# A change to a kernel

A Trainium2 kernel in raw Bass. Each change is traced through the code before it is run; then its result is given, and at the end why.

## The inputs

From the reference program:

~~~python
kernel_name = 'mk_decoder_postln_d1_seqx_r8_68d850'
~~~

The reference program's inputs, by name, type and shape:

~~~text
x: float32 [64, 64, 128]
ctx_768: float32 [64, 64, 96]
L0_attn_g1: float32 [128]
L0_attn_Wq: float32 [1024, 128]
L0_attn_Wkv: float32 [128, 128]
L0_attn_Wout: float32 [128, 1024]
L0_attn_g2: float32 [128]
L0_xattn_Wq: float32 [128, 1024]
L0_xattn_Wk: float32 [96, 1024]
L0_xattn_Wv: float32 [96, 1024]
L0_xattn_Wo: float32 [1024, 128]
L0_xattn_bo: float32 [128]
L0_ffn_Wr: float32 [8, 128]
L0_ffn_br: float32 [8]
L0_ffn_Wl1: float32 [8, 128, 512]
L0_ffn_bl1: float32 [8, 512]
L0_ffn_Wl2: float32 [8, 256, 128]
L0_ffn_bl2: float32 [8, 128]
L0_ffn_biases_N: float32 [8]
~~~

## The kernel

This version passes the check below. Parts that the changes do not touch are left out, as marked.

~~~python
from contextlib import ExitStack
import concourse.bass as bass
from concourse import mybir
F32 = mybir.dt.float32
F32R = mybir.dt.float32r
BF16 = mybir.dt.bfloat16
U32 = mybir.dt.uint32
ALU = mybir.AluOpType
ACT = mybir.ActivationFunctionType
AX = mybir.AxisListType
P = 128
D = 128
SEQ = 64
PB = P // SEQ
HEADS = 16
DH = 64
NBLK = HEADS * DH // P
HBLK = NBLK // 2
EPS = 1e-5
FUTURE = -32768.0
def later(t, n):
    return t >= n if isinstance(t, int) else True
def decoder(nc, x, ctxT, g1, wqT, wkvT, woutT, g2, xwq, xwk, xwvT, xwo, bo, wrT, br, wl1, bl1, wl2, bl2, bN, out, xbuf, zbuf):
    TOK = x.shape[0]
    T = TOK // P
# ... lines 26 to 32 left out
    W = NBLK * P
    HW = W // 2
# ... lines 35 to 41 left out
    ROW = D + 2
# ... lines 43 to 45 left out
    NVO = HEADS * D // HW
    HVO = HEADS // NVO
    ctx = ExitStack()
    with ctx:
        def sb(name, shape, dt=F32):
            return ctx.enter_context(nc.sbuf_tensor(name, shape, dt))
        def sem(name):
            return ctx.enter_context(nc.semaphore(name))
        bank = [ctx.enter_context(nc.psum_tensor(f"bank{i}", [P, 512], F32)) for i in range(8)]
        ident = sb("ident", [P, P])
        ident_b = sb("ident_b", [P, P], BF16)
        causal = sb("causal", [P, HEADS // 2, SEQ], BF16)
# ... lines 58 to 61 left out
        caps = sb("caps", [P, HEADS + 1])
        g1_sb = sb("g1_sb", [P, 1])
        g2_sb = sb("g2_sb", [P, D])
        bo_sb = sb("bo_sb", [P, D])
# ... lines 66 to 68 left out
        wq_hi, wq_lo = sb("wq_hi", [P, W], F32R), sb("wq_lo", [P, W], F32R)
        wkv_sb = sb("wkv_sb", [P, 2 * DH])
        arena = sb("arena", [P, 4 * W + DH])
        wout_sb = arena[:, 0:W].rearrange("p (a d) -> p a d", a=NBLK)
        qn = arena[:, W:2 * W]
        OT = arena[:, 2 * W:3 * W].rearrange("p (a q) -> p a q", a=NBLK)
        wide = arena[:, 3 * W:4 * W + DH]
        xwq_hi, xwk_hi = sb("xwq_hi", [P, W], F32R), sb("xwk_hi", [CD, W], F32R)
        xwq_lo, xwk_lo = sb("xwq_lo", [P, W], F32R), sb("xwk_lo", [CD, W], F32R)
        early = sb("early", [P, 2 * W])
        xwvT_sb = early[:, 0:NBLK * CD].rearrange("p (a c) -> p a c", a=NBLK)
        xwo_sb = early[:, W:2 * W].rearrange("p (a d) -> p a d", a=NBLK)
        sg = early[:, W:W + W // 2].rearrange("p (b h) -> p b h", b=2)
        vo_hi, vo_lo = sb("vo_hi", [CD, NVO, HW], F32R), sb("vo_lo", [CD, NVO, HW], F32R)
# ... lines 83 to 86 left out
        wl2_sb = sb("wl2_sb", [P, NE, NH, D])
        b2_sb = early[0:3, 0:W]
        b2_up = early[0:3, W:W + W // 2].bitcast(BF16)
        b2_part = sb("b2_part", [3, NE, D], BF16)
        part = sb("part", [3, 3])
        X = sb("X", [P, T, D])
# ... lines 93 to 96 left out
        xn = sb("xn", [P, 2, D])
        xs = sb("xs", [P, 2, D])
        yS = sb("yS", [P, D])
        yg = sb("yg", [P, D])
        vS = sb("vS", [P, 2, DH])
        xT = sb("xT", [P, 2, P])
        xT_hi, xT_lo = sb("xT_hi", [P, 2, P], F32R), sb("xT_lo", [P, 2, P], F32R)
        ssq = sb("ssq", [P, HEADS + 1])
        rq = sb("rq", [P, HEADS + 1])
# ... lines 106 to 111 stand in the diff
        PT = sb("PT", [P, W])
        L = sb("L", [P, HEADS])
        rL = sb("rL", [P, 2, HEADS])
        mx = sb("mx", [P, HEADS])
        st2 = sb("st2", [P, 6])
        mv2 = sb("mv2", [P, 2])
        ve2 = sb("ve2", [P, 1])
        rs2 = sb("rs2", [P, 1])
        r1 = sb("r1", [P, D])
        r2 = sb("r2", [P, D])
# ... lines 122 to 143 left out
        before = sb("before", [P, G + 1, NE], BF16)
# ... lines 145 to 169 left out
        pastB = PR[:, 0, 0:(J - J_A) * (NE - 1)].rearrange("p (j e) -> p j e", j=J - J_A)
        over = xn[:, :, :].rearrange("p a d -> p (a d)").rearrange("p (e t) -> p e t", e=NE)
        til_to = yS[:, 0:NE * NE].rearrange("p (a e) -> p a e", a=NE)
        xin = KBD[:, :, :, :, :].rearrange("p a b c d -> p (a b c d)")[:, 0:XB * ROW]\
            .rearrange("p (b d) -> p b d", b=XB)
        yb = PT[:, :].rearrange("p (b d) -> p b d", b=YB)
        gT = stage[:, :].rearrange("p (b h) -> p b h", b=2)
        VBD_z = VBD[:, :, :, :, :].rearrange("p a b c d -> p (a b c d)")
        z_pair = [v.rearrange("p (t k d) -> p t k d", t=2 * GT, k=K2) for v in (
            VBD_z[:, 0:2 * W], VBD_z[:, 2 * W:4 * W], PR[:, :, :].rearrange("p a w -> p (a w)"),
            QT[:, :, :, :].rearrange("p a b c -> p (a b c)"))]
# ... lines 181 to 192 left out
        for c in range(2):
            slices.append((wqT[:, c * HW:(c + 1) * HW], P, wq_hi[:, c * HW:(c + 1) * HW], wq_lo[:, c * HW:(c + 1) * HW]))
        for src, rows, hi, lo in ((xwq, P, xwq_hi, xwq_lo), (xwk, CD, xwk_hi, xwk_lo)):
            for c in range(2):
                cs = slice(c * HW, (c + 1) * HW)
                slices.append((src[:, cs], rows, hi[:, cs], lo[:, cs]))
        SELF_SPLITS, CROSS_SPLITS, ALL_SPLITS = 2, 6, len(slices)
        def staging(n):
# ... lines 201 to 207 stand in the diff
            "k", "kbd0", "kbd1", "kbd2", "kbd3", "u", "u0", "u1", "u2", "u3", "s", "max", "sub", "exp", "norm", "sum",
            "pT_ps", "pT", "y", "r", "rb", "z1", "zrstd", "x2")}
        f = {n: sem("f_" + n) for n in (
            "ids", "xg", "T_ps", "T", "sc_ps", "sc", "scored", "sh", "ex", "top", "picks", "picked", "before", "pos", "where",
            "slot_f", "slot", "pex", "gates", "gate", "b2", "sent0", "sent1", "tableA", "tableB")}
        hs = {n: sem("h_" + n) for n in (
            "x0", "x1", "x2", "x3", "w0", "w1", "w2", "w3", "T1", "xT", "L1", "b1_now", "silu", "gT",
            "L2", "y", "yb", "put0", "put1", "put2", "put3", "put4", "put5", "put6", "put7", "b1")}
        o = {n: sem("o_" + n) for n in (
            "z0", "z1", "z2", "z3", "z4", "z5", "z6", "z7", "sum", "stats", "mean", "var", "rstd", "nb", "yo", "out")}
# ... lines 218 to 274 left out
        def of_tile(fn, i, q, back):
            t = i - back
            if isinstance(t, int) and not 0 <= t < J:
# ... lines 278 to 282 left out
        def pool_copy(dst, src):
            one = ones[:, :]
            if len(src.shape) == 3:
                one = one.unsqueeze(2)
            return nc.gpsimd.tensor_tensor(dst, src, one.broadcast_to(list(src.shape)), ALU.mult)
# ... lines 288 to 290 left out
        def b_k(copy, eng, t, c):
# ... lines 292 to 294 left out
            for h in range(2):
                r = slice(h * DH, (h + 1) * DH)
                copy(KBD[r, :, :, 2 * c:2 * c + 2, r].rearrange("d p s a k -> d (p s) a k"),
                     bank[CHUNK_BANK[c]][r, :].rearrange("d (a s k) -> d s a k", a=2, k=SEQ))\
                    .then_inc(b[f"kbd{c}"], 1)
# ... lines 300 to 311 left out
        def stage_of(fn, i, p, back):
            t = i - back
            if isinstance(t, int) and not 0 <= t < T:
                return
            fn(t, (p - back) % 2)
        @block.sync
        def _(sp):
# ... lines 319 to 323 left out
            for n, (src, rows, _, _) in enumerate(slices):
# ... lines 325 to 327 left out
                if n == 1:
                    sp.dma_start(wout_sb[:, :, :], woutT).then_inc(w_out, 16)
# ... lines 330 to 332 left out
            sp.dma_start(xbuf.rearrange("(p a) d -> p a d", p=P),
                         blank[:, :].bitcast(F32).unsqueeze(1).broadcast_to([P, xbuf.shape[0] // P, ROW])).then_inc(w_ids, 16)
# ... lines 335 to 372 left out
        def _(pool):
# ... lines 374 to 376 left out
            nc.gpsimd.memset(ident[:, :], 1.0).then_inc(consts, 1)
            nc.gpsimd.memset(ones[:, :], 1.0)
            nc.gpsimd.memset(ident_b[:, :], 1.0)
            nc.gpsimd.memset(causal[:, :, :], 0.0).then_inc(consts, 1)
            nc.gpsimd.memset(mhalf[:, :], -0.5).then_inc(consts, 1)
            nc.gpsimd.memset(euler[:, :], 2.718281828459045).then_inc(consts, 1)
            nc.gpsimd.memset(caps[:, 0:HEADS], 16.0e12).then_inc(consts, 1)
            nc.gpsimd.memset(caps[:, HEADS:HEADS + 1], 1.0e12).then_inc(consts, 1)
# ... lines 385 to 396 left out
            pool.wait_ge(consts, 8 + PB)
# ... lines 398 to 405 left out
            nc.gpsimd.memset(blank[:, D:D + 1], NOWHERE).then_inc(consts, 1)
# ... lines 407 to 424 left out
            def norms(t, p):
                pool.wait_ge(a["ssq"], t + 1)
                if later(t, 1):
                    pool.wait_ge(a["cap"], t)
                nc.gpsimd.tensor_tensor(rq[:, :], ssq[:, :], mhalf[:, 0:HEADS + 1], ALU.pow).then_inc(a["pow"], 1)
            def weights(t, p):
                pool.wait_ge(a["sum"], 2 * t + 2)
                v = PR[:, p, :].rearrange("q (h k) -> q h k", k=SEQ)
                nc.gpsimd.tensor_tensor(v, v, rL[:, p, :].unsqueeze(2).broadcast_to([P, HEADS, SEQ]), ALU.mult)\
                  .then_inc(a["norm"], 1)
# ... lines 435 to 446 left out
            def body(i, p):
                if isinstance(i, int) and i == T - 1:
# ... lines 449 to 456 left out
            def b_weights(t, p):
                pool.wait_ge(b["sum"], 2 * t + 2)
                v = PR[:, p, :].rearrange("q (h k) -> q h k", k=SEQ)
                nc.gpsimd.tensor_tensor(v, v, rL[:, p, :].unsqueeze(2).broadcast_to([P, HEADS, SEQ]), ALU.mult)\
                  .then_inc(b["norm"], 1)
# ... lines 462 to 491 left out
            def route_ids(g):
# ... lines 493 to 496 left out
                nc.gpsimd.iota(xg[:, :, :, D:D + 1].bitcast(U32), pattern=[[1, K2], [K2, GT], [0, 1]],
# ... lines 498 to 511 left out
            def put(t, q):
                pool.wait_ge(hs["yb"], t + 1)
                at = bass.IndirectOffsetOnAxis(ap=xin[:, t % XB, D:D + 1].bitcast(U32), axis=0)
# ... lines 515 to 529 left out
        def _(act):
            def x_T(t, p):
                act.wait_ge(a["xT_ps"], t + 1)
                if later(t, 2):
                    act.wait_ge(a["q"], 2 * (t - 1))
                    act.wait_ge(a["xlo"], t - 1)
                nc.scalar.activation(xT[:, p, :], bank[0][:, 0:P], ACT.Copy, scale=g1_sb[:, 0:1]).then_inc(a["xT"], 1)
                act.wait_ge(a["xT"], t + 1)
                nc.scalar.activation(xT_hi[:, p, :], xT[:, p, :], ACT.Copy).then_inc(a["xhi"], 1)
            def vo_round(c):
# ... lines 540 to 574 stand in the diff
                    act.wait_ge(a["o"], 2 * t)
                v = PT[:, :].rearrange("k (s a q) -> k s a q", s=PB, a=NBLK)
                act.wait_ge(a["pT_ps"], 2 * t + c + 1)
                nc.scalar.activation(v[:, :, c * HBLK:(c + 1) * HBLK, :],
                                     bank[4 + c][:, :].rearrange("k (a s q) -> k s a q", a=HBLK, s=PB),
                                     ACT.Copy).then_inc(a["pT"], 1)
            def o_T(t, p, s):
                if later(t, 1):
# ... lines 583 to 589 stand in the diff
                if later(t, 1):
                    act.wait_ge(a["yn"], t)
                nc.scalar.activation(yS[:, :], bank[0][:, 0:D], ACT.Copy).then_inc(a["yS"], 1)
            act.dma_start(xwvT_sb[:, :, :], xwvT).then_inc(w_vo, 16)
            act.dma_start(xwo_sb[:, :, :], xwo).then_inc(w_vo, 16)
            act.dma_start(cT[:, :, :], ctxT[:, 0:2 * P].rearrange("c (a t) -> c a t", a=2)).then_inc(b["ctx"], 16)
            act.wait_ge(w_in, 32)
            act.wait_ge(zeroed, 1)
            def body(i, p):
                if isinstance(i, int) and i == 0:
                    x_T(0, 0)
# ... lines 601 to 610 stand in the diff
                if isinstance(i, int) and i == 0:
                    for c in range(NVO):
                        vo_round(c)
            pipeline(act, body, A_FIRST, T - 1)
            def x_hi(t, p):
                act.wait_ge(b["xT_ps"], t - p + 2)
                if later(t, 2):
                    act.wait_ge(b["q"], 2 * (t - p))
                nc.scalar.activation(xT_hi[:, p, :], bank[x_bank(t)][:, p * P:(p + 1) * P], ACT.Copy)\
                  .then_inc(b["xhi"], 1)
            def c_hi(t, p):
# ... lines 622 to 624 left out
                nc.scalar.activation(cT_hi[:, p, :], cT[:, p, :], ACT.Copy).then_inc(b["chi"], 1)
# ... lines 626 to 630 left out
            def b_q(t, c):
# ... lines 632 to 634 left out
                nc.scalar.activation(QT[:, :, 2 * c:2 * c + 2, :],
                                     bank[CHUNK_BANK[c]][:, :].rearrange("d (a p q) -> d p a q", a=2, p=2),
                                     ACT.Copy).then_inc(b["qT"], 1)
            def b_exp(t, p, c):
                act.wait_ge(b["sub"], 2 * t + c + 1)
                v = PR[:, p, c * HW:(c + 1) * HW]
                nc.scalar.activation(v, v, ACT.Exp, scale=DH ** -0.5).then_inc(b["exp"], 1)
            def b_pT(t, p):
                if later(t, 1):
                    act.wait_ge(b["y"], t)
                for c in range(2):
                    act.wait_ge(b["pT_ps"], 2 * t + c + 1)
                    nc.scalar.activation(PT[:, c * HW:(c + 1) * HW], bank[4 + c][:, :], ACT.Copy)\
                      .then_inc(b["pT"], 1)
            def cross(i, p):
# ... lines 650 to 682 left out
                if isinstance(i, int) and i == 0:
# ... lines 684 to 693 left out
            def route_rows(g):
# ... lines 695 to 697 left out
                for k in range(K2):
                    nc.scalar.activation(xg[:, k, :, 0:D], X[:, g * GT:(g + 1) * GT, :], ACT.Copy).then_inc(f["xg"], 1)
            def route_T(g):
# ... lines 701 to 703 left out
                nc.scalar.activation(fT[:, :, :].rearrange("d a t -> d (a t)"), bank[T_bank(g)][:, :], ACT.Copy)\
                  .then_inc(f["T"], 1)
            def route_exp(g):
# ... lines 707 to 709 left out
                nc.scalar.activation(ex[:, :, :], sh[:, :, :], ACT.Exp).then_inc(f["ex"], 1)
# ... lines 711 to 713 left out
            act.wait_ge(b["zero"], 1)
            def x_copy(t, q):
# ... lines 716 to 718 left out
                nc.scalar.activation(xT[:, q % 2, :], bank[0][:, 0:P], ACT.Copy).then_inc(hs["xT"], 1)
# ... lines 720 to 728 left out
            def y_out(t, q):
# ... lines 730 to 732 left out
                nc.scalar.activation(yb[:, t % YB, :], bank[6 + q % 2][:, 0:D], ACT.Copy, scale=xin[:, t % XB, D + 1:ROW])\
# ... lines 734 to 745 left out
            for g in range(G):
                act.wait_ge(o["nb"], g + 1)
                for tt in range(GT):
                    m = nc.scalar.activation(X[:, g * GT + tt, :], bank[SUM_BANK[g]][:, tt * D:(tt + 1) * D], ACT.Identity,
                                             bias=fnb[:, g, tt:tt + 1], scale=frs[:, g, tt:tt + 1])
                m.then_inc(o["yo"], 1)
        @block.vector
# ... lines 753 to 761 stand in the diff
                V.tensor_copy(hi, staging(n)).then_inc(split, 1)
                dve.wait_ge(split, 2 * n + 1)
                V.tensor_tensor(lo, staging(n), hi.bitcast(F32), ALU.subtract).then_inc(split, 1)
            def vo_split(c):
                dve.wait_ge(b["vo_hi"], c + 1)
                V.tensor_tensor(vo_lo[:, c, :], bank[4 + c][0:CD, :], vo_hi[:, c, :].bitcast(F32), ALU.subtract)\
                 .then_inc(b["vo_lo"], 1)
# ... lines 769 to 774 left out
            def ln_b(t, p):
# ... lines 776 to 778 left out
                V.tensor_scalar(xn[:, p, :], X[:, bass.ds(t, 1), :].rearrange("q a d -> q (a d)"), mv[:, p, 0:1],
                                rs[:, p, :], ALU.subtract, ALU.mult).then_inc(a["xn"], 1)
            def x_lo(t, p):
                dve.wait_ge(a["xhi"], t + 1)
                V.tensor_tensor(xT_lo[:, p, :], xT[:, p, :], xT_hi[:, p, :].bitcast(F32), ALU.subtract)\
                  .then_inc(a["xlo"], 1)
            def sums(t, p):
                dve.wait_ge(a["sq"], 3 * (t + 1))
                if later(t, 1):
                    dve.wait_ge(a["pow"], t)
                V.tensor_reduce(ssq[:, :], wide[:, :].rearrange("q (h d) -> q h d", d=DH), AX.X, ALU.add)\
                 .then_inc(a["ssq"], 1)
            def normalise(t, p):
                dve.wait_ge(a["pow"], t + 1)
                if later(t, 1):
# ... lines 794 to 804 stand in the diff
                    hs = slice(c * HEADS // 2, (c + 1) * HEADS // 2)
                    V.tensor_tensor(qn[:, c * HW:(c + 1) * HW].rearrange("q (h d) -> q h d", d=DH),
# ... lines 807 to 812 stand in the diff
                    dve.wait_ge(a["o"], 2 * (t - 1))
                for s in range(PB):
                    for h in range(2):
                        v = V.tensor_copy(VBD[h * DH:(h + 1) * DH, p, s, 0, h * DH:(h + 1) * DH],
                                          vS[s * SEQ:(s + 1) * SEQ, p, :])
                v.then_inc(a["v"], 1)
            def softmax(t, p):
                dve.wait_ge(a["exp"], 2 * (t + 1))
                v = PR[:, p, :].rearrange("q (h k) -> q h k", k=SEQ)
                V.tensor_reduce(L[:, :], v, AX.X, ALU.add).then_inc(a["sum"], 1)
                dve.wait_ge(a["sum"], 2 * t + 1)
                V.reciprocal(rL[:, p, :], L[:, :]).then_inc(a["sum"], 1)
            def tail_a(t, p):
                dve.wait_ge(a["yS"], t + 1)
                V.bn_stats(st2[:, :], yS[:, :]).then_inc(a["y1"], 1)
# ... lines 828 to 831 left out
                V.scalar_tensor_tensor(out=yg[:, :], in0=yS[:, :], scalar=mv2[:, 0:1], in1=g2_sb[:, :],
                                       op0=ALU.subtract, op1=ALU.mult).then_inc(a["yn"], 1)
            def tail_b(t, p):
# ... lines 835 to 838 left out
                V.scalar_tensor_tensor(out=r1[:, :], in0=yg[:, :], scalar=rs2[:, :],
                                       in1=X[:, bass.ds(t, 1), :].rearrange("q a d -> q (a d)"),
                                       op0=ALU.mult, op1=ALU.add).then_inc(a["yr"], 1)
# ... lines 842 to 847 left out
            def tail_c(t, p):
                dve.wait_ge(a["zrstd"], t + 1)
                V.tensor_scalar(X[:, bass.ds(t, 1), :].rearrange("q a d -> q (a d)"), r1[:, :], mv3[:, 0:1],
                                rs3[:, :], ALU.subtract, ALU.mult).then_inc(a["x1"], 1)
# ... lines 852 to 857 left out
            def body(i, p):
                if isinstance(i, int) and i == 0:
                    x_lo(0, 0)
                if isinstance(i, int) and i == 3:
                    dve.wait_ge(x_rest, 16)
                    dve.wait_ge(w_out, 32)
                stage_of(ln_a, i, p, -1)
                stage_of(sums, i, p, 0)
                stage_of(tail_b, i, p, 4)
                stage_of(ln_b, i, p, -1)
                if isinstance(i, int) and 2 <= 2 * i + 1 < ALL_SPLITS:
# ... lines 869 to 876 stand in the diff
                    for c in range(NVO):
                        vo_split(c)
                if isinstance(i, int) and 2 * i + 2 < ALL_SPLITS:
                    split_slice(2 * i + 2)
            pipeline(dve, body, A_FIRST, T - 1)
            def x_lo2(t, p):
                dve.wait_ge(b["xhi"], t - p + 2)
# ... lines 884 to 893 left out
            def b_max(t, p, c):
                dve.wait_ge(b["s"], 2 * t + c + 1)
                v = bank[6][:, :].rearrange("q (h k) -> q h k", k=SEQ)
                V.tensor_reduce(mx[:, 0:HEADS // 2], v, AX.X, ALU.max).then_inc(b["max"], 1)
                dve.wait_ge(b["max"], 2 * t + c + 1)
                if later(t, 2):
                    dve.wait_ge(b["pT_ps"], 2 * (t - 1))
                V.tensor_tensor(PR[:, p, c * HW:(c + 1) * HW].rearrange("q (h k) -> q h k", k=SEQ), v,
                                mx[:, 0:HEADS // 2].unsqueeze(2).broadcast_to([P, HEADS // 2, SEQ]), ALU.subtract)\
                 .then_inc(b["sub"], 1)
            def b_sum(t, p):
                dve.wait_ge(b["exp"], 2 * (t + 1))
                V.tensor_reduce(L[:, :], PR[:, p, :].rearrange("q (h k) -> q h k", k=SEQ), AX.X, ALU.add)\
                 .then_inc(b["sum"], 1)
                dve.wait_ge(b["sum"], 2 * t + 1)
                V.reciprocal(rL[:, p, :], L[:, :]).then_inc(b["sum"], 1)
            def b_tail_a(t, p, bk=1):
                dve.wait_ge(b["y"], t + 1)
                V.tensor_tensor(r1[:, :], bank[bk][:, 0:D], X[:, bass.ds(t, 1), :].rearrange("q a d -> q (a d)"),
# ... lines 913 to 921 left out
            def b_tail_b(t, p):
                dve.wait_ge(b["zrstd"], t + 1)
                V.tensor_scalar(X[:, bass.ds(t, 1), :].rearrange("q a d -> q (a d)"), r2[:, :], mv3[:, 0:1],
                                rs3[:, :], ALU.subtract, ALU.mult).then_inc(b["x2"], 1)
            dve.wait_ge(w_cross, 16)
            def cross(i, p):
                if i == 1:
                    dve.wait_ge(a["pT_ps"], 2 * T)
                    dve.wait_ge(a["norm"], T)
# ... lines 931 to 974 left out
            V.tensor_scalar(before[:, 0, :], eoff[:, :], 1.0 / P, None, ALU.mult).then_inc(f["before"], 1)
            V.tensor_tensor(upto[:, :, :], iota8[:, :].unsqueeze(2).broadcast_to([P, NE, NE]),
                            iota8[:, :].unsqueeze(1).broadcast_to([P, NE, NE]), ALU.is_ge)
            def split_b2(n):
# ... lines 979 to 982 left out
                if n == 1:
                    dve.wait_ge(f["b2"], 1)
                    V.tensor_scalar(out_of, b2_up[:, :], part[:, 0:1], None, ALU.mult).then_inc(f["b2"], 1)
# ... lines 986 to 1000 left out
            def score_add(g):
# ... lines 1002 to 1005 left out
                V.tensor_tensor(sc[:, :, :], bank[score_bank(g)][:, 0:GT * NE].rearrange("p (a b) -> p a b", a=GT),
                                br_sb[:, :].unsqueeze(1).broadcast_to(shape), ALU.add).then_inc(f["sc"], 1)
# ... lines 1008 to 1044 left out
                V.tensor_tensor(before[:, g + 1, :], before[:, g, :], here[:, :], ALU.add).then_inc(f["before"], 1)
            def where_sum(g):
# ... lines 1047 to 1054 left out
                V.tensor_tensor(where[:, :, :, :], pick[:, :, :, :],
                                bank[place_bank(g)][:, GT * NE:2 * GT * NE].rearrange("p (a b) -> p a b", a=GT)
                                .unsqueeze(1).broadcast_to(shape), ALU.mult).then_inc(f["where"], 1)
# ... lines 1058 to 1082 left out
            def table_a_tiles():
                dve.wait_ge(f["tableA"], 1)
                V.tensor_tensor(over[:, :, :], n_tok[:, :].unsqueeze(2).broadcast_to([P, NE, T]),
                                steps_up[:, :].unsqueeze(1).broadcast_to([P, NE, T]), ALU.is_ge).then_inc(f["tableA"], 1)
# ... lines 1087 to 1091 left out
                V.tensor_tensor(til_to[:, :, :], n_rem[:, :].unsqueeze(1).broadcast_to([P, NE, NE]), upto[:, :, :],
                                ALU.mult).then_inc(f["tableA"], 1)
                dve.wait_ge(f["tableA"], 5)
                V.tensor_reduce(til_end[:, :], til_to[:, :, :], AX.X, ALU.add).then_inc(f["tableA"], 1)
            def table_a_done():
# ... lines 1097 to 1103 left out
                V.tensor_scalar(jump[:, :], n_rem[:, :], -float(P), float(CAP), ALU.mult, ALU.add).then_inc(f["tableA"], 1)
            def table_a_rows():
# ... lines 1106 to 1109 left out
                V.tensor_tensor(pastA[:, :, :], til_end[:, 0:NE - 1].unsqueeze(1).broadcast_to(shape),
                                tile_no[:, 0:n].unsqueeze(2).broadcast_to(shape), ALU.is_le).then_inc(f["tableA"], 1)
# ... lines 1112 to 1114 left out
                V.tensor_tensor(pastA[:, :, :], pastA[:, :, :], jump[:, 0:NE - 1].unsqueeze(1).broadcast_to(shape),
                                ALU.mult).then_inc(f["tableA"], 1)
# ... lines 1117 to 1120 left out
                V.scalar_tensor_tensor(out=row_f[:, tiles], in0=tile_no[:, 0:n], scalar=float(P), in1=row_f[:, tiles],
                                       op0=ALU.mult, op1=ALU.add).then_inc(f["tableA"], 1)
                dve.wait_ge(f["tableA"], 14)
                V.tensor_copy(row_tab[:, tiles], row_f[:, tiles]).then_inc(f["tableA"], 1)
            def table_b_tiles():
                dve.wait_ge(f["tableB"], 1)
                V.tensor_tensor(over[:, :, :], n_tok[:, :].unsqueeze(2).broadcast_to([P, NE, T]),
                                steps[:, :].unsqueeze(1).broadcast_to([P, NE, T]), ALU.is_gt).then_inc(f["tableB"], 1)
# ... lines 1129 to 1133 left out
            def table_b_ends():
                dve.wait_ge(f["tableB"], 4)
                V.tensor_tensor(til_to[:, :, :], n_rem[:, :].unsqueeze(1).broadcast_to([P, NE, NE]), upto[:, :, :],
                                ALU.mult).then_inc(f["tableB"], 1)
                dve.wait_ge(f["tableB"], 5)
                V.tensor_reduce(til_end[:, :], til_to[:, :, :], AX.X, ALU.add).then_inc(f["tableB"], 1)
            def table_b_jumps():
# ... lines 1141 to 1145 left out
                V.tensor_scalar(jump[:, :], jump[:, :], float(P), float(CAP), ALU.mult, ALU.add).then_inc(f["tableB"], 1)
            def table_b_rows():
# ... lines 1148 to 1151 left out
                V.tensor_tensor(pastB[:, :, :], til_end[:, 0:NE - 1].unsqueeze(1).broadcast_to(shape),
                                tile_no[:, 0:n].unsqueeze(2).broadcast_to(shape), ALU.is_le).then_inc(f["tableB"], 1)
            def table_b_sums():
# ... lines 1155 to 1160 left out
                V.tensor_tensor(pastB[:, :, :], pastB[:, :, :], jump[:, 0:NE - 1].unsqueeze(1).broadcast_to(shape),
                                ALU.mult).then_inc(f["tableB"], 1)
            def table_b_out():
                tiles = slice(J_A, J)
# ... lines 1165 to 1169 left out
                V.tensor_scalar(til_end[:, 0:1], n_done[:, 0:1], float(P), None, ALU.mult)
                V.scalar_tensor_tensor(out=row_f[:, tiles], in0=tile_no[:, 0:n], scalar=float(P), in1=row_f[:, tiles],
                                       op0=ALU.mult, op1=ALU.add).then_inc(f["tableB"], 1)
# ... lines 1173 to 1184 left out
            def gates(t, q):
# ... lines 1186 to 1189 left out
                for c in range(NH):
                    m = V.scalar_tensor_tensor(out=gT[:, q % 2, c * P:(c + 1) * P],
                                               in0=bank[2 + q % 2][:, (NH + c) * P:(NH + c + 1) * P],
                                               scalar=b1_now[:, q % 2, NH + c:NH + c + 1],
                                               in1=sg[:, q % 2, c * P:(c + 1) * P], op0=ALU.add, op1=ALU.mult)
# ... lines 1195 to 1226 left out
            def out_stats(g):
                dve.wait_ge(o["sum"], g + 1)
                for tt in range(GT):
                    m = V.bn_stats(fst[:, g, tt, :], bank[SUM_BANK[g]][:, tt * D:(tt + 1) * D])
# ... lines 1231 to 1237 left out
            def out_shift(g):
                dve.wait_ge(o["rstd"], g + 1)
                V.scalar_tensor_tensor(out=fnb[:, g, :], in0=fmv[:, g, :, 0], scalar=-1.0, in1=frs[:, g, :],
                                       op0=ALU.mult, op1=ALU.mult).then_inc(o["nb"], 1)
# ... lines 1242 to 1245 left out
            out_shift(G - 1)
        @block.tensor
        def _(pe):
            M = nc.tensor.matmul
            def three(out_, l_hi, l_lo, r_hi, r_lo):
                M(out_, l_hi, r_lo, start=True, stop=False)
                M(out_, l_lo, r_hi, start=False, stop=False)
                return M(out_, l_hi, r_hi, start=False, stop=True)
            def x_T(t, p):
# ... lines 1255 to 1304 stand in the diff
                    pe.wait_ge(a["qT"], 2 * T)
                else:
                    pe.wait_ge(a["qT"], 2 * (t + 1) + c + 1)
                for k in range(HBLK):
                    blk = c * HBLK + k
                    m = nc.tensor.transpose(bank[4 + c][:, k * P:(k + 1) * P], PR[:, p, blk * P:(blk + 1) * P],
                                            ident[:, :])
                m.then_inc(a["pT_ps"], 1)
# ... lines 1313 to 1331 stand in the diff
            pe.wait_ge(consts, 11)
            def vo_product():
                pe.wait_ge(w_vo, 32)
                for c in range(NVO):
                    r = slice(c // 2 * DH, (c // 2 + 1) * DH)
                    for k in range(HVO):
                        blk = c % 2 * HVO + k
                        m = M(bank[4 + c][0:CD, k * D:(k + 1) * D], xwvT_sb[r, blk, :], xwo_sb[r, blk, :],
                              start=True, stop=True)
                    m.then_inc(b["vo"], 1)
            def body(i, p):
                if isinstance(i, int) and i == 0:
# ... lines 1344 to 1346 left out
                    pe.wait_ge(zeroed, 1)
                if isinstance(i, int) and i == 3:
                    pe.wait_ge(w_out, 32)
                stage_of(qkv, i, p, 0)
                if isinstance(i, int) and i == 0:
                    vo_product()
                if isinstance(i, int) and i == 1:
# ... lines 1354 to 1364 stand in the diff
            def bx_T(t, p):
                pe.wait_ge(b["xs"], t + 1)
                if p == 0 and later(t, 1):
                    pe.wait_ge(b["kbd3"], t)
                if isinstance(t, int) and t == 2:
                    pe.wait_ge(a["yS"], T)
                nc.tensor.transpose(bank[x_bank(t)][:, p * P:(p + 1) * P], xs[:, p, :], ident[:, :])\
                  .then_inc(b["xT_ps"], 1)
            def pair_product(t, c, hi, lo, r_hi, r_lo):
                for k in range(2):
                    s = slice((2 * c + k) * P, (2 * c + k + 1) * P)
# ... lines 1376 to 1383 left out
            def b_k(t, c):
                pe.wait_ge(b["clo"], t + 2)
                pe.wait_ge(b["qT"], 2 * t + c + 1)
                pair_product(t, c, xwk_hi, xwk_lo, cT_hi, cT_lo).then_inc(b["k"], 1)
            def b_uv(t, p, c):
                if p:
                    pe.wait_ge(b[f"u{c}"], t)
                else:
                    pe.wait_ge(b[f"kbd{c}"], t + 2)
                    if c == 3:
                        pe.wait_ge(b["xlo"], T if isinstance(t, int) and t + 2 >= T else t + 4)
                three(bank[CHUNK_BANK[c]][:, :], cT_hi[:, p, :], cT_lo[:, p, :], vo_hi[:, c, :], vo_lo[:, c, :])\
                    .then_inc(b["u"], 1)
            def b_s(t, p, c):
                pe.wait_ge(b["qT"], 2 * (t - p) + 2 * c + 2)
                for n in (2 * c, 2 * c + 1):
                    pe.wait_ge(b[f"kbd{n}"], t - p + 2)
                if later(t, 1) or c:
                    pe.wait_ge(b["sub"], 2 * t + c)
                for k in range(HBLK):
                    for s in range(PB):
                        m = M(bank[6][s * SEQ:(s + 1) * SEQ, k * P:(k + 1) * P],
                              QT[:, p, c * HBLK + k, s * SEQ:(s + 1) * SEQ], KBD[:, p, s, c * HBLK + k, :],
                              start=True, stop=True)
                m.then_inc(b["s"], 1)
            def b_pT(t, p):
                pe.wait_ge(b["norm"], t + 1)
                for c in range(2):
                    if later(t, 1):
                        pe.wait_ge(b["pT"], 2 * t)
                    for k in range(HBLK):
                        blk = c * HBLK + k
                        m = nc.tensor.transpose(bank[4 + c][:, k * P:(k + 1) * P], PR[:, p, blk * P:(blk + 1) * P],
                                                ident[:, :])
                    m.then_inc(b["pT_ps"], 1)
            def b_y(t, p, bk=1):
                pe.wait_ge(b["pT"], 2 * (t + 1))
# ... lines 1421 to 1424 left out
                for k in range(NBLK):
                    for s in range(PB):
                        m = M(bank[bk][s * SEQ:(s + 1) * SEQ, 0:D], PT[:, k * P + s * SEQ:k * P + (s + 1) * SEQ],
                              VBD[:, p, s, k, :], start=(k == 0), stop=(k == NBLK - 1))
                m.then_inc(b["y"], 1)
            def route_T(g):
# ... lines 1431 to 1433 left out
                for tt in range(GT):
                    m = nc.tensor.transpose(bank[T_bank(g)][:, tt * P:(tt + 1) * P], X[:, GT * g + tt, :], ident[:, :])
                m.then_inc(f["T_ps"], 1)
            def route_scores(g):
# ... lines 1438 to 1440 left out
                for tt in range(GT):
                    m = M(bank[score_bank(g)][:, tt * NE:(tt + 1) * NE], fT[:, tt, :], wr_sb[:, :], start=True, stop=True)
                m.then_inc(f["sc_ps"], 1)
            def route_places(g):
# ... lines 1445 to 1447 left out
                if g in (G_A - 1, G - 1):
                    pe.wait_ge(f["before"], g + 2)
                    M(bank[place_bank(g)][:, 2 * GT * NE:2 * GT * NE + NE], ones_b[:, :], before[:, g + 1, :],
                      start=True, stop=True)
                M(at, tri_b[:, :], picked[:, :, :], start=True, stop=False)
                for tt in range(GT - 1):
                    M(at[:, tt + 1:GT, :], ones_b[:, :], picked[:, tt:tt + 1, :].broadcast_to([P, GT - 1 - tt, NE]),
                      start=False, stop=False)
                M(at, ones_b[:, :], before[:, g, :].unsqueeze(1).broadcast_to([P, GT, NE]), start=False, stop=True)\
# ... lines 1457 to 1501 left out
            pe.wait_ge(a["kn"], T)
# ... lines 1503 to 1505 left out
            pe.wait_ge(a["oT"], 2 * (T - 1))
            pe.wait_ge(a["exp"], 2 * T)
            pe.wait_ge(split, 2 * CROSS_SPLITS)
            pe.wait_ge(b["zero"], 1)
            def x_T_slot(t, q):
# ... lines 1511 to 1513 left out
                if later(t, 1):
                    pe.wait_ge(hs["xT"], t)
                nc.tensor.transpose(bank[0][:, 0:P], xin[:, t % XB, 0:D], ident[:, :]).then_inc(hs["T1"], 1)
            def layer1(t, q):
                if t < 2:
                    pe.wait_ge(b[f"u{t + 1}"], T)
                pe.wait_ge(hs["xT"], t + 1)
# ... lines 1521 to 1523 left out
                for c in range(2 * NH):
                    m = M(bank[2 + q % 2][:, c * P:(c + 1) * P], w_now[:, q, c * P:(c + 1) * P], xT[:, q % 2, :],
                          start=True, stop=True)
                m.then_inc(hs["L1"], 1)
            def layer2(t, q):
# ... lines 1529 to 1532 left out
                for c in range(NH):
                    M(bank[6 + q % 2][:, 0:D], gT[:, q % 2, c * P:(c + 1) * P],
                          wl2_sb[:, bass.ds(e, 1), c, :].rearrange("h n d -> h (n d)"), start=(c == 0), stop=False)
                M(bank[6 + q % 2][:, 0:D], ones_b[0:3, :], b2_part[:, bass.ds(e, 1), :].rearrange("r n d -> r (n d)"),
# ... lines 1537 to 1553 left out
            def sum_free(g):
                n = SUM_BANK[g]
                if n == 0:
                    pe.wait_ge(hs["xT"], J)
                elif n == 1:
                    pe.wait_ge(f["where"], G)
                elif n in (2, 3):
                    pe.wait_ge(hs["gT"], J)
                elif n in (6, 7):
                    pe.wait_ge(hs["yb"], J)
            for g in range(G):
                sum_free(g)
                M(bank[SUM_BANK[g]][:, :], ident[:, :], X[:, g * GT:(g + 1) * GT, :].rearrange("q a d -> q (a d)"),
                  start=True, stop=False)
            for g in range(G):
                pe.wait_ge(o[f"z{g}"], 16)
                M(bank[SUM_BANK[g]][:, :], ident[:, :], z_group[g][:, :, 0, :], start=False, stop=False)
                M(bank[SUM_BANK[g]][:, :], ident[:, :], z_group[g][:, :, 1, :], start=False, stop=True).then_inc(o["sum"], 1)
def kernel(x, ctx_768, L0_attn_g1, L0_attn_Wq, L0_attn_Wkv, L0_attn_Wout, L0_attn_g2, L0_xattn_Wq, L0_xattn_Wk,
# ... lines 1573 to 1577 left out
    def lay(v, shape=None, order=None):
        v = np.asarray(v)
        if shape is not None:
            v = v.reshape(shape)
        if order is not None:
            v = v.transpose(order)
        return np.ascontiguousarray(v)
    B, S, width = x.shape
    NE, _, H2 = L0_ffn_Wl1.shape
    arrays = {
        "x": lay(x, (B * S, width)),
        "ctxT": lay(ctx_768, (B * S, -1), (1, 0)),
# ... lines 1590 to 1596 stand in the diff
        "xwvT": lay(L0_xattn_Wv, (-1, NBLK, P), (2, 1, 0)),
        "xwo": lay(L0_xattn_Wo, (NBLK, P, width), (1, 0, 2)),
        "bo": lay(L0_xattn_bo),
        "wrT": lay(L0_ffn_Wr, None, (1, 0)),
        "br": lay(L0_ffn_br),
        "wl1": lay(L0_ffn_Wl1, None, (1, 0, 2)),
        "bl1": lay(L0_ffn_bl1, (NE, H2 // P, P), (2, 0, 1)),
        "wl2": lay(L0_ffn_Wl2, (NE, H2 // 2 // P, P, width), (2, 0, 1, 3)),
        "bl2": lay(L0_ffn_bl2, (-1,)),
        "bN": lay(L0_ffn_biases_N),
# ... lines 1607 to 1609 left out
    out = nc.dram_tensor("out", (B * S, width), F32, kind="ExternalOutput").ap()
    rows = NE * B * S + 8 * P
    xbuf = nc.dram_tensor("xbuf", (rows, width + 2), F32, kind="Internal").ap()
    zbuf = nc.dram_tensor("zbuf", (2 * B * S, width), F32, kind="Internal").ap()
    decoder(nc, *args, out, xbuf, zbuf)
    r = run_bass_kernel_spmd(nc, [{f"in_{n}": v for n, v in arrays.items()}], core_ids=[0])
    return r.results[0]["out"].reshape(B, S, width)
~~~

## The check

Each version is built for the chip and then run in the instruction-level simulator with its race detector on. The run must end, and the outputs must be finite and agree with the reference within bounds. A version can fail by a data race, a semaphore race, a deadlock, NaN or inf, wrong values, a read of memory that it has not written, or a refusal by the build. The simulator fills memory that was never written with NaN and refuses most reads of bytes that still belong to an earlier tile. The race detector takes semaphore waits and drains, with what follows from them, as order. Queue order serves between TensorE's matmuls and transposes, except in the row-tile case below; on another engine it does not order a compute instruction's write after an earlier compute instruction's read, whatever the distance. It also counts as data races, when nothing orders them, two engines on one PSUM bank and 32-partition quadrant, reads included; two matmuls from different row tiles of one tiling mode into one bank and quadrant; and two Pool instructions in which different Q7 cores both read or both write the same 16 partitions, the cores being counted from each operand's start partition. A wait on an engine's compute instruction covers its earlier compute instructions. Most reads of SBUF or PSUM bytes last written under another tensor's name are refused, padding included.

## Change 1, to the kernel above

~~~diff
--- before.py
+++ after.py
@@ -106,6 +106,7 @@
         rinv = sb("rinv", [P, HEADS + 1])
         kn = sb("kn", [P, PB, DH])
         QT = sb("QT", [P, 2, NBLK, P])
+        kT = sb("kT", [P, 2, P])
         KBD = sb("KBD", [P, 2, PB, NBLK, P])
         VBD = sb("VBD", [P, 2, PB, NBLK, P])
         PR = sb("PR", [P, 2, W])
@@ -201,7 +202,7 @@
             return PT[:, n * HW:(n + 1) * HW] if n < SELF_SPLITS else stage[0:slices[n][1], :]
         a = {n: sem("a_" + n) for n in (
             "stats", "rstd", "xn", "xT_ps", "xT", "xhi", "xlo", "kv", "q", "sq", "vS", "v", "ssq", "pow",
-            "cap", "qn", "kn", "knT", "kbd", "qT_ps", "qT", "s", "exp", "sum", "norm", "pT_ps", "pT",
+            "cap", "qn", "kn", "knT", "kT", "qT_ps", "qT", "s", "exp", "sum", "norm", "pT_ps", "pT",
             "o", "oT", "y", "yS", "y1", "yrstd", "yn", "yr", "z1", "zrstd", "x1")}
         b = {n: sem("b_" + n) for n in (
             "vo", "vo_hi", "vo_lo", "zero", "ctx", "chi", "clo", "xs", "xT_ps", "xhi", "xlo", "q", "qT",
@@ -540,35 +541,31 @@
                 act.wait_ge(b["vo"], c + 1)
                 nc.scalar.activation(vo_hi[:, c, :], bank[4 + c][0:CD, :], ACT.Copy).then_inc(b["vo_hi"], 1)
             def squares(t, p):
-                act.wait_ge(a["kv"], t + 1)
                 if later(t, 1):
                     act.wait_ge(a["ssq"], t)
-                nc.scalar.activation(wide[:, W:W + DH], bank[1][:, 0:DH], ACT.Square).then_inc(a["sq"], 1)
-                if later(t, 2):
-                    act.wait_ge(a["v"], t - 1)
-                nc.scalar.activation(vS[:, p, :], bank[1][:, DH:2 * DH], ACT.Copy).then_inc(a["vS"], 1)
                 for c in range(2):
                     act.wait_ge(a["q"], 2 * t + c + 1)
                     nc.scalar.activation(wide[:, c * HW:(c + 1) * HW], bank[2 + c][:, :], ACT.Square)\
                       .then_inc(a["sq"], 1)
+                act.wait_ge(a["kv"], t + 1)
+                nc.scalar.activation(wide[:, W:W + DH], bank[1][:, 0:DH], ACT.Square).then_inc(a["sq"], 1)
+                if later(t, 2):
+                    act.wait_ge(a["v"], t - 1)
+                nc.scalar.activation(vS[:, p, :], bank[1][:, DH:2 * DH], ACT.Copy).then_inc(a["vS"], 1)
             def q_T(t, p):
-                act.wait_ge(a["knT"], t + 1)
                 if later(t, 2):
                     act.wait_ge(a["s"], 2 * (t - 1))
-                for h in range(2):
-                    r = slice(h * DH, (h + 1) * DH)
-                    k = nc.scalar.activation(KBD[r, p, :, 0, r], bank[7][r, 0:P].rearrange("d (s k) -> d s k", s=PB),
-                                             ACT.Copy)
-                k.then_inc(a["kbd"], 1)
                 for c in range(2):
                     act.wait_ge(a["qT_ps"], 2 * t + c + 1)
                     nc.scalar.activation(QT[:, p, c * HBLK:(c + 1) * HBLK, :].rearrange("d a q -> d (a q)"),
                                          bank[4 + c][:, :], ACT.Copy).then_inc(a["qT"], 1)
+                act.wait_ge(a["knT"], t + 1)
+                nc.scalar.activation(kT[:, p, :], bank[6][:, 0:P], ACT.Copy).then_inc(a["kT"], 1)
             def exp_half(t, p, c):
                 if later(t, 2):
                     act.wait_ge(a["pT_ps"], 2 * (t - 1))
                 act.wait_ge(a["s"], 2 * t + c + 1)
-                nc.scalar.activation(PR[:, p, c * HW:(c + 1) * HW], bank[6][:, :], ACT.Exp, scale=16.0)\
+                nc.scalar.activation(PR[:, p, c * HW:(c + 1) * HW], bank[6 + c][:, :], ACT.Exp, scale=16.0)\
                   .then_inc(a["exp"], 1)
             def p_T(t, p, c):
                 if later(t, 1):
@@ -583,7 +580,7 @@
                     act.wait_ge(a["y"], t)
                 act.wait_ge(a["o"], 2 * t + s + 1)
                 nc.scalar.activation(OT[:, :, s * SEQ:(s + 1) * SEQ],
-                                     bank[0 if s else 7][:, :].rearrange("d (a q) -> d a q", a=NBLK), ACT.Copy)\
+                                     bank[4 + s][:, :].rearrange("d (a q) -> d a q", a=NBLK), ACT.Copy)\
                   .then_inc(a["oT"], 1)
             def y_evac(t, p):
                 act.wait_ge(a["y"], t + 1)
@@ -601,10 +598,10 @@
                 stage_of(squares, i, p, 0)
                 stage_of(q_T, i, p, 1)
                 stage_of(y_evac, i, p, 3)
-                stage_of(lambda t, q: exp_half(t, q, 0), i, p, 1)
                 stage_of(lambda t, q: p_T(t, q, 0), i, p, 2)
                 stage_of(lambda t, q: p_T(t, q, 1), i, p, 2)
                 stage_of(x_T, i, p, -1)
+                stage_of(lambda t, q: exp_half(t, q, 0), i, p, 1)
                 stage_of(lambda t, q: exp_half(t, q, 1), i, p, 1)
                 stage_of(lambda t, q: o_T(t, q, 0), i, p, 2)
                 stage_of(lambda t, q: o_T(t, q, 1), i, p, 2)
@@ -753,9 +750,8 @@
         def _(dve):
             V = nc.vector
             V.memset(seen[:, :], 0.0)
-            V.memset(KBD[:, :, :, 0, :], 0.0)
             V.memset(VBD[:, :, :, 0, :], 0.0).then_inc(zeroed, 1)
-            V.memset(KBD[:, :, :, 1:NBLK, :], 0.0).then_inc(b["zero"], 1)
+            V.memset(KBD[:, :, :, :, :], 0.0).then_inc(b["zero"], 1)
             def split_slice(n):
                 _, rows, hi, lo = slices[n]
                 dve.wait_ge(staged, 16 * max(n + 1, SELF_SPLITS))
@@ -794,11 +790,6 @@
                     dve.wait_ge(a["kn"], t)
                 V.tensor_tensor(rinv[:, :], rq[:, :], caps[:, :], ALU.min).then_inc(a["cap"], 1)
                 dve.wait_ge(a["cap"], t + 1)
-                dve.wait_ge(a["vS"], t + 1)
-                if later(t, 1):
-                    dve.wait_ge(a["knT"], t)
-                V.tensor_scalar(kn[:, :, :], bank[1][:, 0:DH].unsqueeze(1).broadcast_to([P, PB, DH]),
-                                rinv[:, HEADS:HEADS + 1], None, ALU.mult).then_inc(a["kn"], 1)
                 for c in range(2):
                     if later(t, 1):
                         dve.wait_ge(a["qT_ps"], 2 * t)
@@ -807,6 +798,11 @@
                                     bank[2 + c][:, :].rearrange("q (h d) -> q h d", d=DH),
                                     rinv[:, hs].unsqueeze(2).broadcast_to([P, HEADS // 2, DH]), ALU.mult)\
                      .then_inc(a["qn"], 1)
+                dve.wait_ge(a["vS"], t + 1)
+                if later(t, 1):
+                    dve.wait_ge(a["knT"], t)
+                V.tensor_scalar(kn[:, :, :], bank[1][:, 0:DH].unsqueeze(1).broadcast_to([P, PB, DH]),
+                                rinv[:, HEADS:HEADS + 1], None, ALU.mult).then_inc(a["kn"], 1)
             def v_bd(t, p):
                 dve.wait_ge(a["vS"], t + 1)
                 if later(t, 2):
@@ -869,8 +865,8 @@
                     split_slice(2 * i + 1)
                 stage_of(tail_a, i, p, 3)
                 stage_of(v_bd, i, p, 1)
+                stage_of(x_lo, i, p, -1)
                 stage_of(normalise, i, p, 0)
-                stage_of(x_lo, i, p, -1)
                 stage_of(softmax, i, p, 1)
                 stage_of(tail_c, i, p, 4)
                 if isinstance(i, int) and i == 0:
@@ -1255,50 +1251,52 @@
                 pe.wait_ge(a["xn"], t + 1)
                 if later(t, 4):
                     pe.wait_ge(a["yS"], t - 3)
-                elif t:
+                if later(t, 1):
                     pe.wait_ge(a["xT"], t)
                 nc.tensor.transpose(bank[0][:, 0:P], xn[:, p, :], ident[:, :]).then_inc(a["xT_ps"], 1)
             def qkv(t, p):
                 pe.wait_ge(a["xT"], t + 1)
-                if later(t, 1):
-                    pe.wait_ge(a["kn"], t)
-                M(bank[1][:, 0:2 * DH], xT[:, p, :], wkv_sb[:, :], start=True, stop=True).then_inc(a["kv"], 1)
                 pe.wait_ge(a["xlo"], t + 1)
-                if later(t, 1):
-                    pe.wait_ge(a["qn"], 2 * t)
                 for c in range(2):
+                    if later(t, 1):
+                        pe.wait_ge(a["qn"], 2 * (t - 1) + c + 1)
                     s = slice(c * HW, (c + 1) * HW)
                     three(bank[2 + c][:, :], xT_hi[:, p, :], xT_lo[:, p, :], wq_hi[:, s], wq_lo[:, s])\
                         .then_inc(a["q"], 1)
+                if later(t, 1):
+                    pe.wait_ge(a["kn"], t)
+                M(bank[1][:, 0:2 * DH], xT[:, p, :], wkv_sb[:, :], start=True, stop=True).then_inc(a["kv"], 1)
             def qk_T(t, p):
-                pe.wait_ge(a["kn"], t + 1)
-                if later(t, 2):
-                    pe.wait_ge(a["oT"], 2 * (t - 1))
-                elif t:
-                    pe.wait_ge(a["kbd"], t)
-                nc.tensor.transpose(bank[7][:, 0:P], kn[:, :, :].rearrange("q s d -> q (s d)"), ident[:, :])\
-                  .then_inc(a["knT"], 1)
                 for c in range(2):
                     pe.wait_ge(a["qn"], 2 * t + c + 1)
                     if later(t, 2):
-                        pe.wait_ge(a["pT"], 2 * (t - 2) + c + 1)
+                        pe.wait_ge(a["oT"], 2 * (t - 2) + c + 1)
                     for k in range(HBLK):
                         blk = c * HBLK + k
                         m = nc.tensor.transpose(bank[4 + c][:, k * P:(k + 1) * P], qn[:, blk * P:(blk + 1) * P],
                                                 ident[:, :])
                     m.then_inc(a["qT_ps"], 1)
-            def scores(t, p, c):
-                pe.wait_ge(a["kbd"], t + 1)
-                pe.wait_ge(a["qT"], 2 * t + c + 1)
-                if later(t, 1) or c:
-                    pe.wait_ge(a["exp"], 2 * t + c)
-                M(bank[6][:, :], ident_b[:, :], causal[:, :, :].rearrange("q h k -> q (h k)"), start=True, stop=False)
-                for k in range(HBLK):
-                    for s in range(PB):
-                        m = M(bank[6][s * SEQ:(s + 1) * SEQ, k * P:(k + 1) * P],
-                              QT[:, p, c * HBLK + k, s * SEQ:(s + 1) * SEQ], KBD[:, p, s, 0, :],
-                              start=False, stop=(k == HBLK - 1))
-                m.then_inc(a["s"], 1)
+                pe.wait_ge(a["kn"], t + 1)
+                if later(t, 1):
+                    pe.wait_ge(a["exp"], 2 * t - 1)
+                nc.tensor.transpose(bank[6][:, 0:P], kn[:, :, :].rearrange("q s d -> q (s d)"), ident[:, :])\
+                  .then_inc(a["knT"], 1)
+            def scores(t, p):
+                pe.wait_ge(a["kT"], t + 1)
+                pe.wait_ge(a["qT"], 2 * t + 2)
+                if later(t, 1):
+                    pe.wait_ge(a["exp"], 2 * t)
+                for h in range(2):
+                    M(bank[6 + h][:, :], ident_b[:, :], causal[:, :, :].rearrange("q h k -> q (h k)"), start=True, stop=False)
+                for k in range(NBLK):
+                    for h in range(2):
+                        r = slice(h * DH, (h + 1) * DH)
+                        for s in range(PB):
+                            m = M(bank[6 + h][s * SEQ:(s + 1) * SEQ, k * SEQ:(k + 1) * SEQ],
+                                  QT[r, p, k, s * SEQ:(s + 1) * SEQ], kT[r, p, s * SEQ:(s + 1) * SEQ],
+                                  start=False, stop=(k == NBLK - 1))
+                        if k == NBLK - 1:
+                            m.then_inc(a["s"], 1)
             def p_T(t, p, c):
                 pe.wait_ge(a["norm"], t + 1)
                 if isinstance(t, int) and t + 1 >= T:
@@ -1313,19 +1311,13 @@
             def values(t, p, s):
                 pe.wait_ge(a["pT"], 2 * (t + 1))
                 pe.wait_ge(a["v"], t + 1)
-                if s and isinstance(t, int) and t >= T - 3:
-                    pe.wait_ge(a["xT"], T)
-                    pe.wait_ge(a["yS"], t)
-                elif s:
-                    pe.wait_ge(a["xT"], t + 4)
-                elif isinstance(t, int) and t == T - 1:
-                    pe.wait_ge(a["oT"], 2 * t)
-                else:
-                    pe.wait_ge(a["kbd"], t + 2)
-                M(bank[0 if s else 7][:, :], VBD[:, p, s, 0, :], PT[:, s * HW:(s + 1) * HW], start=True, stop=True)\
+                M(bank[4 + s][:, :], VBD[:, p, s, 0, :], PT[:, s * HW:(s + 1) * HW], start=True, stop=True)\
                     .then_inc(a["o"], 1)
             def project(t, p):
                 pe.wait_ge(a["oT"], 2 * (t + 1))
+                pe.wait_ge(a["xT"], T if isinstance(t, int) and t >= T - 3 else t + 4)
+                if later(t, 1):
+                    pe.wait_ge(a["yS"], t)
                 for k in range(NBLK):
                     m = M(bank[0][:, 0:D], OT[:, k, :], wout_sb[:, k, :], start=(k == 0), stop=(k == NBLK - 1))
                 m.then_inc(a["y"], 1)
@@ -1354,11 +1346,10 @@
                     pe.wait_ge(b["vo_lo"], NVO)
                 stage_of(qk_T, i, p, 1)
                 stage_of(project, i, p, 3)
-                stage_of(lambda t, q: scores(t, q, 0), i, p, 1)
                 stage_of(lambda t, q: p_T(t, q, 0), i, p, 2)
                 stage_of(lambda t, q: p_T(t, q, 1), i, p, 2)
                 stage_of(x_T, i, p, -1)
-                stage_of(lambda t, q: scores(t, q, 1), i, p, 1)
+                stage_of(scores, i, p, 1)
                 stage_of(lambda t, q: values(t, q, 0), i, p, 2)
                 stage_of(lambda t, q: values(t, q, 1), i, p, 2)
             pipeline(pe, body, A_FIRST, T - 1)
@@ -1590,7 +1581,7 @@
         "g1": lay(L0_attn_g1),
         "wqT": lay(L0_attn_Wq, None, (1, 0)),
         "wkvT": lay(L0_attn_Wkv, None, (1, 0)),
-        "woutT": lay(L0_attn_Wout, (width, NBLK, P), (2, 1, 0)),
+        "woutT": lay(L0_attn_Wout, (width, NBLK // 2, 2, 2, DH), (2, 4, 3, 1, 0)).reshape(P, NBLK, width),
         "g2": lay(L0_attn_g2),
         "xwq": lay(L0_xattn_Wq),
         "xwk": lay(L0_xattn_Wk),
~~~

### Trace

1. Hunks in order.
- `kT` [P,2,P] fp32 is added, 1 KiB per partition.
- Semaphore `a["kbd"]` becomes `a["kT"]`.
- ACT `squares`: q squares first, then kv and vS. `q_T`: no KBD write; QT first, then `kT` from bank 6. `exp_half` reads bank 6+c. `o_T` reads bank 4+s. In the ACT body, exp 0 moves behind `x_T`.
- DVE: one KBD memset on `b["zero"]`; qn before kn; `x_lo` before `normalise`.
- PE: `x_T` waits, `qkv` order, `qk_T` waits and bank 6, `scores` in 64-row tiles into banks 6 and 7, `values` into 4+s, `project` waits, body order.
- Host: `woutT` is permuted.

2. Names and space. Every printed use of `a["kbd"]` is gone; the left-out lines are marked as untouched. `kT` is written by ACT `q_T` before `scores` reads it, by `pe.wait_ge(a["kT"], t + 1)`. The space total cannot be formed; growth is 1 KiB.

3. Head order. QT block k, partition h*64+d, is head 2k+h. `scores` puts it in bank 6+h at columns k*64, so PR position h*8+k holds head 2k+h. Transposed block a has position 2a+j on rows j*64. With a = h*4+kk, the head is 2(2kk+j)+h, channel kk*256+j*128+h*64+d. The host reshapes to (width, kk, j, h, d), and the order (2,4,3,1,0) gives (j,d,h,kk,width), reshaped to [j*64+d, h*4+kk, width]. That matches OT. Mask, L and rL are per position, so they follow.

4. kT contents. `kn` holds k twice, so its transpose carries k^T on rows 0-63 and 64-127, columns being tokens. `kT[r, p, s*SEQ...]` is sequence s, on the same rows as QT[r]. K=64, M=64, N=64: legal tile (64h, 64s), output at partition 64s. Columns 0 to 511 are all covered over k = 0..7.

5. Do row tiles share a bank? h=0 goes to bank 6 only, h=1 to bank 7 only. The two causal matmuls use all 128 rows, another tiling mode, and share array rows with what follows; the Trainium skill's PSUM page says matmuls start and complete in program order. The causal start clears the whole bank's bits and sets all columns, so start=False adds everywhere. The open point is how the detector orders a full-row matmul before the row-64 tile in bank 7; the stated conflict needs one tiling mode, which this is not.

6. Can `a["s"]` be met by the wrong increment? At k=7, h=0 increments, then h=1. exp 0 waits for 2t+1. The Trainium skill's TensorE page finds completion in pc order across row tiles, so the first is h=0's. `vo_product` also increments `b["vo"]` from tile 0 (c=1), then tile 64 (c=2), with per-value waits. While ACT reads bank 6, only bank 7 is still written.

7. xT after the `qkv` swap. ACT `x_T(t)` waits q >= 2(t-1), which no longer covers kv(t-2), now issued after it. Is xT[:,p] overwritten under that matmul? In trip i=t-1 `squares(t-1)` comes first with `act.wait_ge(a["kv"], t)`, so kv(t-1) and everything before it are done. For t=2 that is kv >= 2. Closed.

8. Banks 1, 2 and 3. q(t,c) waits qn >= 2(t-1)+c+1; qn(t-1) follows cap, pow, ssq and all three sq, so ACT's reads are over too. kv(t) waits kn >= t, and kn waited for vS. `rinv`: the rewrite at t waits kn >= t, now the last reader. qn and kn are protected by qT_ps >= 2t and knT >= t.

9. Banks 4 and 5. Trip i runs `qk_T(i-1)`, `p_T(i-2)`, `values(i-2)`.
- t=0: the vo_lo wait at i=1 frees them from `vo_product`.
- t=1: `scores(0)` waited qT >= 2.
- t=2, c=0: oT >= 1, the read of values(0,0).
- Middle: oT >= 2(t-2)+c+1 is exactly the last reader. `p_T(t,c)` waits qT(t+1,c), and `values` waits pT >= 2(t+1).
- `p_T(T-1)` has no qk_T of its own trip before it; its bank was last read by o_T(T-2), and PE's separate `pe.wait_ge(a["oT"], 2 * (T - 1))` waits for that. Closed there.

10. Banks 6 and 7. `qk_T(t)` waits exp >= 2t-1, exp_half(t-1,0), the last reader of bank 6; at t=1 that is 1. `scores` waits exp >= 2t, freeing bank 7, and kT t+1, freeing bank 6. Rewrites of `kT` and QT wait s >= 2(t-1). At t=0 the vo_lo wait serves.

11. Bank 0. `project(t)` runs in trip t+3 after x_T(t+3), whose count is t+4; for t >= T-3 it is T. yS >= t covers the earlier evacuation. PE `x_T(t)` follows project(t-4) and waits yS >= t-3 and xT >= t. OT is rewritten after y >= t.

12. A cycle through `x_lo` moved before `normalise`? x_lo(i+1) needs ACT `x_T(i+1)`, needing PE `x_T(i+1)`, behind qkv(i), qk_T(i-1), project(i-3), p_T(i-2). Those need qn and kn of i-1, oT(i-3), exp(i-2,0) and norm(i-2), all of trip i-1, qT(i-1) and yS(i-3), which ACT makes in this trip ahead of its `x_T(i+1)`, and xn(i+1), issued by ln_b earlier in this trip. ACT ahead of it: squares(i) needs ssq(i-1) and v(i-2); q_T(i-1) needs s(i-3); y_evac(i-3) needs yn(i-4); p_T needs o(i-3). None needs normalise(i). In trip 0 `vo_product` waits on DMA only, and `vo_round` stands after ACT `x_T(1)`. exp 0 behind x_T matches PE's order. No cycle.

13. Into cross attention. PE waits `pe.wait_ge(a["exp"], 2 * T)`, so ACT's reads of banks 6 and 7 are over; PE's last self stage `project(T-1)` waits oT >= 2T, after which banks 4 and 5 are free; kn, and the qn ahead of it on DVE, are awaited by `pe.wait_ge(a["kn"], T)`. Counts of s, exp, oT and o per tile stay 2. KBD's zeros come early on DVE, and many later DVE increments are awaited before cross copies write it; the copy's own waits are left out. `zeroed` still covers VBD block 0, the only part self attention reads.

14. Weighing. No race, stall or wrong layout was traced. The riskiest new access is the 64-row `scores` into banks 6 and 7, closed by `bank[6 + h]` keeping each row tile to its own bank; the reuse of banks 4 and 5 is closed by `pe.wait_ge(a["oT"], 2 * (t - 2) + c + 1)`. Remaining doubt lies in the detector's view of full-row against row-64 order in bank 7, and in unseen cross waits. The forecast is a pass.

Verdict before the run: it passes the check (chance of passing: 82 in 100).

### Result

The version passed the check. It also gave the right result on a Trainium2 chip.

## Why change 1 passed

A near version failed with a data race:

~~~text
PsumBankConflict: PSUM bank conflict (core 0): PE WRITE(bank0) and the earlier Activation READ(bank0) both use PSUM bank 0, partitions 0-31, and nothing orders them: the earlier instruction is Activation instruction #22 and engine PE is only synchronized with Activation instructions through #18.
Prior Instruction I-2339 : ACT Activation wait:S[a_knT]>=1 out=[dt.float32@kT_set:[[256, 128], [1, 128]]] in=[dt.float32@bank0_set+256:[[512, 128], [1, 128]], 0, 1, 0] func=ActivationFunctionType.Copy  update:S[a_kT]++1
[cut]
~~~

From that version to this one:

~~~diff
--- before.py
+++ after.py
@@ -561,5 +561,5 @@
                                          bank[4 + c][:, :], ACT.Copy).then_inc(a["qT"], 1)
                 act.wait_ge(a["knT"], t + 1)
-                nc.scalar.activation(kT[:, p, :], bank[0][:, 2 * P:3 * P], ACT.Copy).then_inc(a["kT"], 1)
+                nc.scalar.activation(kT[:, p, :], bank[6][:, 0:P], ACT.Copy).then_inc(a["kT"], 1)
             def exp_half(t, p, c):
                 if later(t, 2):
@@ -587,5 +587,5 @@
                 if later(t, 1):
                     act.wait_ge(a["yn"], t)
-                nc.scalar.activation(yS[:, :], bank[0][:, P:2 * P], ACT.Copy).then_inc(a["yS"], 1)
+                nc.scalar.activation(yS[:, :], bank[0][:, 0:D], ACT.Copy).then_inc(a["yS"], 1)
             act.dma_start(xwvT_sb[:, :, :], xwvT).then_inc(w_vo, 16)
             act.dma_start(xwo_sb[:, :, :], xwo).then_inc(w_vo, 16)
@@ -1250,4 +1250,6 @@
             def x_T(t, p):
                 pe.wait_ge(a["xn"], t + 1)
+                if later(t, 4):
+                    pe.wait_ge(a["yS"], t - 3)
                 if later(t, 1):
                     pe.wait_ge(a["xT"], t)
@@ -1277,6 +1279,6 @@
                 pe.wait_ge(a["kn"], t + 1)
                 if later(t, 1):
-                    pe.wait_ge(a["kT"], t)
-                nc.tensor.transpose(bank[0][:, 2 * P:3 * P], kn[:, :, :].rearrange("q s d -> q (s d)"), ident[:, :])\
+                    pe.wait_ge(a["exp"], 2 * t - 1)
+                nc.tensor.transpose(bank[6][:, 0:P], kn[:, :, :].rearrange("q s d -> q (s d)"), ident[:, :])\
                   .then_inc(a["knT"], 1)
             def scores(t, p):
@@ -1314,8 +1316,9 @@
             def project(t, p):
                 pe.wait_ge(a["oT"], 2 * (t + 1))
+                pe.wait_ge(a["xT"], T if isinstance(t, int) and t >= T - 3 else t + 4)
                 if later(t, 1):
                     pe.wait_ge(a["yS"], t)
                 for k in range(NBLK):
-                    m = M(bank[0][:, P:2 * P], OT[:, k, :], wout_sb[:, k, :], start=(k == 0), stop=(k == NBLK - 1))
+                    m = M(bank[0][:, 0:D], OT[:, k, :], wout_sb[:, k, :], start=(k == 0), stop=(k == NBLK - 1))
                 m.then_inc(a["y"], 1)
             pe.wait_ge(consts, 11)
~~~

The likeliest breaks were the new tenants of shared banks, since the conflict rule goes by PSUM bank and 32-partition quadrant, not by column. The message names that rule and the skill's PSUM page states it too.

In the near version the key transpose sat in `bank[0][:, 2 * P:3 * P]`, beside the x transpose and the projection. The prior instruction, waiting on `S[a_knT]>=1`, is the first `kT` copy, ACT #22. The bank 0 write is likely PE `x_T(2)` in trip 1. It waited for `xT` to reach 2, an ACT copy of trip 0, while the `kT` copy of tile 0 is queued in trip 1. Its wait on `xn` reaches further, since `ln_b(2)` follows `sums(1)`, which waited for the three squares of tile 1. Counting the three DMAs first, the last of these squares is ACT #18 and the `kT` copy is #22, which fits "only synchronized ... through #18".

Here the transpose is in `bank[6][:, 0:P]`. It waits `pe.wait_ge(a["exp"], 2 * t - 1)`, the last reader of bank 6. `scores` waits `pe.wait_ge(a["kT"], t + 1)` before writing there.

Bank 0 keeps two users. `project(t)` waits `xT` to t+4 (T at the end), and `x_T(t)` waits `pe.wait_ge(a["yS"], t - 3)`. Removing either of those alone was not run.

Row tiles stay apart through `bank[6 + h]`, and banks 4 and 5 through `pe.wait_ge(a["oT"], 2 * (t - 2) + c + 1)`.

The trace in hindsight. Steps 10 and 11 decide it: exp >= 2t-1 is the read of half 0 of tile t-1, and the xT and yS counts order both users of bank 0. The pass settles the doubt of steps 5 and 14 about full-row causal matmuls before the row-64 tiles for the checker, and the chip gave the right result as well. Step 12 used norm(i-2), whose place in the Pool body is left out, and step 13 rested partly on left-out cross waits; the pass fits both. The trace did not single out bank 0 as a tempting home for the key transpose.

To carry over. When a change moves a PSUM tile into or out of a shared bank, check every other engine's access to that bank and quadrant, disjoint columns included, and count whether the writer's waits reach the last reader of each tenant.
